# A change to a kernel

A Trainium2 kernel in raw Bass. Each change is traced through the code before it is run; then its result is given, and at the end why.

## The inputs

From the reference program:

~~~python
kernel_name = 'mk_seq_preln_d2_jaxref_r8_64d589'
~~~

The reference program's inputs, by name, type and shape:

~~~text
L0_attn_x: float32 [4, 1024, 128]
L0_attn_q_heads: float32 [128, 128]
L0_attn_k_heads: float32 [128, 128]
L0_attn_v_heads: float32 [128, 128]
L0_attn_output_proj: float32 [128, 128]
L0_ffn_Wfc_s: float32 [128, 512]
L0_ffn_bfc_s: float32 [512]
L0_ffn_Wproj_s: float32 [512, 128]
L0_ffn_bproj_s: float32 [128]
L0_ffn_Wr: float32 [128, 8]
L0_ffn_Wfc: float32 [8, 128, 512]
L0_ffn_bfc: float32 [8, 512]
L0_ffn_Wproj: float32 [8, 512, 128]
L0_ffn_bproj: float32 [8, 128]
L1_attn_Wq: float32 [128, 16, 64]
L1_attn_Wkv_down: float32 [128, 32]
L1_attn_Wk_up: float32 [32, 16, 64]
L1_attn_Wv_up: float32 [32, 16, 64]
L1_attn_Wout: float32 [16, 64, 128]
L1_ffn_gate_w: float32 [16, 128]
L1_ffn_expert_bias: float32 [16]
L1_ffn_w_gate: float32 [16, 128, 128]
L1_ffn_w_up: float32 [16, 128, 128]
L1_ffn_w_down: float32 [16, 128, 128]
L1_ffn_shared_gate_w: float32 [128, 128]
L1_ffn_shared_up_w: float32 [128, 128]
L1_ffn_shared_down_w: float32 [128, 128]
~~~

## The kernel

This version passes the check below. Parts that the changes do not touch are left out, as marked.

~~~python
from contextlib import ExitStack
import concourse.bass as bass
from concourse import mybir
F32 = mybir.dt.float32
F32R = mybir.dt.float32r
BF16 = mybir.dt.bfloat16
ALU = mybir.AluOpType
ACT = mybir.ActivationFunctionType
AXX = mybir.AxisListType.X
P = 128
D = 128
BATCH, SEQ = 4, 1024
TOK = BATCH * SEQ
TILES = TOK // P
ST = 512
NST = TOK // ST
TPS = ST // P
TPB = SEQ // P
HEADS = 16
# ... lines 20 to 22 left out
def lin(g, a, c):
    u, par = g
    return u * (2 * a) + (par * a + c)
def rounds(eng, n):
    yield 0
    with eng.Fori(1, n) as u:
        yield u
def wait_past(eng, sem, value):
    if not isinstance(value, int) or value > 0:
        eng.wait_ge(sem, value)
class Shared:
    def __init__(self, nc, ctx):
        self.nc, self.ctx = nc, ctx
        sb = lambda n, s, d: ctx.enter_context(nc.sbuf_tensor(n, s, d))
        self.ident, self.ident_bf = sb("ident", [P, P], F32), sb("ident_bf", [P, P], BF16)
        self.mask_q, self.mask_k = sb("mask_q", [P, P], BF16), sb("mask_k", [P, P], BF16)
# ... lines 39 to 41 left out
    def sem(self, name):
        return self.ctx.enter_context(self.nc.semaphore(name))
def causal_pieces():
    full, partial = [], []
    for j in range(TPB):
        for half in range(SEQ // ST):
            q0, q1 = max(j * P, half * ST), (half + 1) * ST
            if q0 < q1:
                (full if q1 - q0 == ST else partial).append((j, q0, q1))
    pieces = [[seg] for seg in full]
    while partial:
        seg = partial.pop(0)
        mate = next(s for s in partial if s[2] - s[1] + seg[2] - seg[1] == ST)
        partial.remove(mate)
        pieces.append([seg, mate])
    return pieces
PIECES = causal_pieces()
NP = len(PIECES)
def ln_stats(k, name, load=None):
    nc, sem = k.nc, k.sem
    stats_done, combined, std_ready = sem(name + "_stats"), sem(name + "_comb"), sem(name + "_std")
    x_loaded = sem(name + "_xld")
    st = k.stats
    with nc.Block() as block:
# ... lines 66 to 70 left out
        def _(dve):
            if load is not None:
                dve.wait_ge(x_loaded, 16 * 2)
            with dve.Fori(0, TILES // 4) as u:
                for t in range(4):
                    last = nc.vector.bn_stats(st[:, bass.ds(u * 4 + t, 1), :].rearrange("p o s -> p (o s)"),
# ... lines 77 to 84 left out
            mean_e, m2_e, mean_o, m2_o = (st[:, :, i] for i in (1, 2, 4, 5))
            nc.vector.tensor_tensor(k.mean[:, :], mean_e, mean_o, ALU.add).then_inc(combined, 1)
            nc.vector.tensor_tensor(k.tmp[:, :], mean_e, mean_o, ALU.subtract).then_inc(combined, 1)
            nc.vector.tensor_tensor(k.rstd[:, :], m2_e, m2_o, ALU.add).then_inc(combined, 1)
# ... lines 89 to 93 left out
            link(nc.vector.scalar_tensor_tensor(k.rstd[:, :], k.tmp[:, :], D / 4.0, k.rstd[:, :], ALU.mult, ALU.add))
            link(nc.vector.tensor_scalar(k.rstd[:, :], k.rstd[:, :], 1.0 / D, EPS, ALU.mult, ALU.add))
            dve.wait_ge(std_ready, 1)
            link(nc.vector.reciprocal(k.rstd[:, :], k.rstd[:, :]))
# ... lines 98 to 104 left out
        last = nc_ts(k, xn[:, t, :], tile)
    last.then_inc(ready, 1)
def nc_ts(k, out, tile):
    one = bass.ds(tile, 1)
    return k.nc.vector.tensor_scalar(out, k.x[:, one, :].rearrange("p o d -> p (o d)"), k.mean[:, one], k.rstd[:, one],
                                     ALU.subtract, ALU.mult)
def project_0(k, w_q, w_k, w_v, scr_q, scr_k, scr_v):
    nc, sem = k.nc, k.sem
    VW = 9
    with ExitStack() as c:
        sb = lambda n, s, d: c.enter_context(nc.sbuf_tensor(n, s, d))
        pb = lambda n: c.enter_context(nc.psum_tensor(n, [P, ST], F32))
# ... lines 117 to 121 left out
        v1 = [sb(f"p0_v{i}", [P, TPS, HEADS, VW], F32) for i in range(2)]
# ... lines 123 to 125 left out
        loaded, ones, xn_ready, xT_done, xnT_ready = (sem("p0_" + n) for n in ("ld", "ones", "xn", "xT", "xnT"))
        q_done, k_done, v_done, hi_ready, lo_ready, v_ready = (sem("p0_" + n) for n in ("q", "k", "v", "hi", "lo", "vr"))
        stored = [sem(f"p0_st{i}") for i in range(2)]
        NSTORE = 8
        with nc.Block() as block:
            @block.sync
            def _(sp):
                for dst, src in ((wq, w_q), (wk, w_k), (wv, w_v)):
                    sp.dma_start(dst[:, :], src).then_inc(loaded, 16)
                for u in rounds(sp, NST // 2):
                    for par in range(2):
                        g = (u, par)
                        cols = slice(par * ST, (par + 1) * ST)
                        for n, scr in enumerate((scr_q, scr_k)):
# ... lines 140 to 169 left out
            def _(act):
                act.wait_ge(ones, 2)
                for u in rounds(act, NST // 2):
                    for par in range(2):
                        g = (u, par)
                        act.wait_ge(xT_done, lin(g, 1, 1))
                        nc.scalar.copy(xnT[par][:, :], xT_ps[par][:, :]).then_inc(xnT_ready, 1)
                        wait_past(act, stored[par], 16 * NSTORE * u)
                        for n, done in enumerate((q_done, k_done)):
                            act.wait_ge(done, lin(g, 1, 1))
                            nc.scalar.copy(hi[par][n][:, :], qk_ps[par][n][:, :]).then_inc(hi_ready, 1)
                        act.wait_ge(v_done, lin(g, 1, 1))
                        nc.scalar.copy(v1[par][:, :, :, 0:VW - 1],
                                       v_ps[par][:, :].rearrange("p (t h c) -> p t h c", t=TPS, h=HEADS)).then_inc(v_ready, 1)
            @block.tensor
            def _(pe):
                pe.wait_ge(loaded, 48)
                for u in rounds(pe, NST // 2):
                    for par in range(2):
                        g = (u, par)
                        pe.wait_ge(xn_ready, lin(g, 1, 1))
                        for t in range(TPS):
                            last = nc.tensor.transpose(xT_ps[par][:, t * P:(t + 1) * P], xn[par][:, t, :], k.ident[:, :])
                        last.then_inc(xT_done, 1)
                        pe.wait_ge(xnT_ready, lin(g, 1, 1))
                        wait_past(pe, lo_ready, 4 * u)
                        nc.tensor.matmul(qk_ps[par][0][:, :], wq[:, :], xnT[par][:, :], start=True, stop=True).then_inc(q_done, 1)
                        nc.tensor.matmul(qk_ps[par][1][:, :], wk[:, :], xnT[par][:, :], start=True, stop=True).then_inc(k_done, 1)
                        wait_past(pe, v_ready, 2 * u)
                        for t in range(TPS):
                            last = nc.tensor.matmul(v_ps[par][:, t * D:(t + 1) * D], xnT[par][:, t * P:(t + 1) * P], wv[:, :],
                                                    start=True, stop=True)
                        last.then_inc(v_done, 1)
def attention(k, name, HG, R, VD, scale, load_q, load_k, load_v, shared_k, out):
    nc, sem = k.nc, k.sem
    NG = BATCH * HEADS // HG
# ... lines 206 to 263 stand in the diff
            with eng.Fori(1, NG // 2 - 1) as u:
                step((u, 0))
# ... lines 266 to 275 stand in the diff
                def load_T(g):
# ... lines 277 to 353 stand in the diff
            @block.tensor
            def _(pe):
# ... lines 356 to 445 stand in the diff
    NC = NHG * GW // P
    with ExitStack() as c:
        sb = lambda n, s, d: c.enter_context(nc.sbuf_tensor(name + n, s, d))
        w = w_out
        stage = [sb(f"st{i}", [P, TPS, NHG * GW], F32) for i in range(2)]
        aT = [sb(f"aT{i}", [P, NC, ST], F32) for i in range(2)]
        aT_ps = [c.enter_context(nc.psum_tensor(name + f"aps{i}", [P, ST], F32)) for i in range(4)]
        y_ps = [c.enter_context(nc.psum_tensor(name + f"y{i}", [P, ST], F32)) for i in range(2)]
        staged, turned, aT_ready, y_ready, added = (sem(name + n) for n in ("sg", "tr", "aT", "y", "add"))
        with nc.Block() as block:
            @block.gpsimd
            def _(pool):
                for u in rounds(pool, NST // 2):
                    for par in range(2):
                        wait_past(pool, turned, u * (2 * NC))
                        for t in range(TPS):
                            last = nc.gpsimd.tensor_copy(
                                stage[par][:, t, :].rearrange("p (g c) -> p g c", g=NHG),
                                attn[:, bass.ds(u * NHG, NHG), par * TPS + t, :])
                            last.then_inc(staged, 1)
            @block.tensor
            def _(pe):
                for u in rounds(pe, NST // 2):
                    for par in range(2):
                        g = (u, par)
                        pe.wait_ge(staged, lin(g, TPS, TPS))
                        for n in range(NC):
# ... lines 473 to 477 left out
                            for t in range(TPS):
                                last = nc.tensor.transpose(aT_ps[m][:, t * P:(t + 1) * P], stage[par][:, t, n * P:(n + 1) * P],
                                                           k.ident[:, :])
# ... lines 481 to 489 left out
            def _(act):
                for u in rounds(act, NST // 2):
                    for par in range(2):
                        g = (u, par)
                        wait_past(act, y_ready, u * 2)
                        for n in range(NC):
                            act.wait_ge(turned, lin(g, NC, n + 1))
                            nc.scalar.copy(aT[par][:, n, :], aT_ps[(par * NC + n) % 4][:, :]).then_inc(aT_ready, 1)
            @block.vector
            def _(dve):
                for u in rounds(dve, NST // 2):
                    for par in range(2):
# ... lines 502 to 504 left out
                        nc.vector.tensor_tensor(rows, y_ps[par][:, :].rearrange("p (t d) -> p t d", t=TPS), rows,
                                                ALU.add).then_inc(added, 1)
def route(k, name, E, K, w_router, bias_row, xnT, gateT):
    nc, sem = k.nc, k.sem
# ... lines 509 to 511 left out
    with ExitStack() as c:
        sb = lambda n, s, d: c.enter_context(nc.sbuf_tensor(name + n, s, d))
        pb = lambda n: c.enter_context(nc.psum_tensor(name + n, [P, ST], F32))
        wr = sb("wr", [P, E], F32)
        bias = sb("bias", [P, E], F32)
        held = sb("held", [P, 1], F32)
# ... lines 518 to 531 left out
        loaded, filled, xn_ready, xT_done, xs_ready, x_kept = (sem(name + n) for n in ("ld", "fl", "xn", "xT", "xs", "xk"))
        l_done, lg_ready, pr_ready, chain, g_done, g_kept, gt_ready = (
            sem(name + n) for n in ("l", "lg", "pr", "ch", "gd", "gk", "gt"))
        with nc.Block() as block:
# ... lines 536 to 541 left out
            def _(pe):
                pe.wait_ge(loaded, LOADED)
                def gates(g):
                    pe.wait_ge(gt_ready, lin(g, 1, 1))
                    for t in range(TPS):
                        last = nc.tensor.transpose(g_ps[g[1]][0:2 * E, t * P:(t + 1) * P],
                                                   gt[g[1]][:, t, :, :].rearrange("p a e -> p (a e)"), k.ident[:, :])
                    last.then_inc(g_done, 1)
                for u in rounds(pe, NST // 2):
                    for par in range(2):
                        g = (u, par)
                        pe.wait_ge(xn_ready, lin(g, 1, 1))
                        for t in range(TPS):
                            last = nc.tensor.transpose(xT_ps[par][:, t * P:(t + 1) * P], xn[par][:, t, :], k.ident[:, :])
# ... lines 556 to 563 left out
            def _(act):
                for u in rounds(act, NST // 2):
                    for par in range(2):
# ... lines 567 to 569 left out
                        nc.scalar.copy(xs[par][:, :], xT_ps[par][:, :]).then_inc(xs_ready, 1)
# ... lines 571 to 576 left out
                        nc.scalar.copy(gateT[:, bass.ds(lin(g, ST, 0), ST)], g_ps[par][0:2 * E, :]).then_inc(g_kept, 1)
# ... lines 578 to 588 left out
            def _(dve):
# ... lines 590 to 593 left out
                def steps(u, par, per):
                    g = (u, par)
                    def link(ins):
                        count[0] += 1
                        ins.then_inc(chain, 1)
                        dve.wait_ge(chain, u * per + count[0])
                    def hold():
                        nc.vector.memset(held[:, :], 0.0)
                    normalise(k, dve, xn[par], g, xn_ready)
                    logits = l_ps[par][:, 0:TPS * E].rearrange("p (t e) -> p t e", t=TPS)
                    wide = lambda a: a.unsqueeze(2).broadcast_to([P, TPS, E])
# ... lines 605 to 607 left out
                    if K == 2:
                        link(nc.vector.tensor_reduce(s, logits, AXX, ALU.max))
# ... lines 610 to 612 left out
                        for t in range(TPS):
                            n = nc.vector.max(srt[par][:, t, :], pr[par][:, t, 0:E])
                            n.then_inc(chain, 1)
                        count[0] += TPS
                        dve.wait_ge(chain, u * per + count[0])
                        link(nc.vector.tensor_copy(top[par][:, :, 0:K], srt[par][:, :, 0:K]))
                        values, chosen = pr[par], p
                    else:
                        nc.vector.tensor_copy(lg[par][:, :, :], logits).then_inc(lg_ready, 1)
                        dve.wait_ge(pr_ready, lin(g, 1, 1))
                        link(nc.vector.tensor_scalar(p, p, 1.0, None, ALU.add))
                        link(nc.vector.reciprocal(p, p))
                        link(nc.vector.tensor_tensor(sel[par][:, :, :], p, bias[:, :].unsqueeze(1).broadcast_to([P, TPS, E]), ALU.add))
                        hold()
                        for t in range(TPS):
                            nc.vector.max(top[par][:, t, :], sel[par][:, t, :]).then_inc(chain, 1)
                        count[0] += TPS
                        dve.wait_ge(chain, u * per + count[0])
                        values, chosen = sel[par], sel[par][:, :, :]
                    hold()
                    for t in range(TPS):
                        nc.vector.match_replace(rep[par][:, t, :], top[par][:, t, :], values[:, t, :], TAKEN).then_inc(chain, 1)
                    count[0] += TPS
                    dve.wait_ge(chain, u * per + count[0])
# ... lines 637 to 639 left out
                    link(nc.vector.tensor_reduce(s, r, AXX, ALU.add))
                    link(nc.vector.reciprocal(s, s))
# ... lines 642 to 654 left out
def moe_0(k, w_fc, b_fc, w_proj, b_proj, b_proj_s, xnT, gateT, sel):
    nc, sem = k.nc, k.sem
    E, NCH = 8, 4
    NE = E + 1
    NH = NE * NCH
    with ExitStack() as c:
        sb = lambda n, s, d: c.enter_context(nc.sbuf_tensor("m0_" + n, s, d))
        pb = lambda n: c.enter_context(nc.psum_tensor("m0_" + n, [P, ST], F32))
# ... lines 663 to 672 left out
        b_ps, t_ps = pb("b"), pb("t")
        loaded, split, fc_done, h_ready, y_done = (sem("m0_" + n) for n in ("ld", "sp", "fc", "h", "y"))
        gb_done, gb_ready, summed, turned, added = (sem("m0_" + n) for n in ("gd", "gb", "sum", "tr", "add"))
        NDVE = 1 + 2 * E
        with nc.Block() as block:
# ... lines 678 to 685 left out
            def _(pe):
                pe.wait_ge(loaded, 16 * (4 + 2 * NE))
                pe.wait_ge(split, 2)
                def supertile(g, u, par):
# ... lines 690 to 717 left out
                    for t in range(TPS):
                        last = nc.tensor.transpose(t_ps[:, t * P:(t + 1) * P], acc[par][:, t * P:(t + 1) * P], k.ident[:, :])
# ... lines 720 to 724 left out
            def _(act):
                act.wait_ge(loaded, 16 * (4 + 2 * NE))
                for u in rounds(act, NST // 2):
                    for par in range(2):
                        g = (u, par)
                        for n in range(NH):
# ... lines 731 to 734 left out
                            if ch == 0 and e:
                                wait_past(act, gb_done, lin(g, E, e))
                                wait_past(act, summed, lin(g, NDVE, 2 * (e - 2) if e >= 3 else 0))
                                nc.scalar.copy(gb[e % 2][:, :], b_ps[:, :]).then_inc(gb_ready, 1)
            @block.vector
            def _(dve):
# ... lines 741 to 744 left out
                def supertile(g, par):
                    n = 0
                    def step():
                        nonlocal n
                        n += 1
                        return lin(g, NDVE, n)
                    dve.wait_ge(y_done, lin(g, NE, 1))
                    wait_past(dve, turned, g[0] * 2)
                    nc.vector.tensor_scalar(acc[par][:, :], y_ps[0][:, :], bps[:, 0:1], None, ALU.add)\
# ... lines 754 to 756 left out
                    for e in range(1, NE):
# ... lines 758 to 760 left out
                        dve.wait_ge(summed, step())
                        nc.vector.tensor_tensor(acc[par][:, :], acc[par][:, :], prod[e % 2][:, :], ALU.add).then_inc(summed, 1)
                        dve.wait_ge(summed, step())
                    dve.wait_ge(turned, lin(g, 1, 1))
                    rows = k.x[:, bass.ds(lin(g, TPS, 0), TPS), :]
                    nc.vector.tensor_tensor(rows, t_ps[:, :].rearrange("p (t d) -> p t d", t=TPS), rows, ALU.add)\
# ... lines 767 to 770 left out
def absorb(k, w_qT, w_kT, w_vT, w_out, a_q, a_v):
    nc, sem = k.nc, k.sem
    HD, LD = 64, 32
    HPC = P // LD
    with ExitStack() as c:
        sb = lambda n, s: c.enter_context(nc.sbuf_tensor("ab_" + n, s, F32))
# ... lines 777 to 780 left out
        loaded, q_done, v_done, kept = (sem("ab_" + n) for n in ("ld", "q", "v", "kept"))
# ... lines 782 to 803 left out
def project_1(k, a_q, w_kv, scr_q, scr_k, scr_v):
    nc, sem = k.nc, k.sem
    LD = 32
    NC = HEADS * LD // P
    NT = NC + 1
    with ExitStack() as c:
        sb = lambda n, s, d: c.enter_context(nc.sbuf_tensor("p1_" + n, s, d))
        pb = lambda n: c.enter_context(nc.psum_tensor("p1_" + n, [P, ST], F32))
# ... lines 812 to 818 left out
        t_ps = [pb(f"t{i}") for i in range(NT)]
        v_ps = pb("v")
        loaded, ones, xn_ready, xT_done, xnT_ready, t_done, v_done, hi_ready, lo_ready, v_ready = (
            sem("p1_" + n) for n in ("ld", "ones", "xn", "xT", "xnT", "t", "v", "hi", "lo", "vr"))
        stored = [sem(f"p1_st{i}") for i in range(2)]
        NSTORE = 2 * NT + 1
        rows = [P] * NC + [LD]
        with nc.Block() as block:
# ... lines 827 to 849 left out
            def _(dve):
                for u in rounds(dve, NST // 2):
                    for par in range(2):
# ... lines 853 to 856 left out
                        for n in range(NT):
                            dve.wait_ge(hi_ready, lin(g, NT, n + 1))
                            nc.vector.tensor_tensor(lo[par][0:rows[n], n, :], t_ps[n][0:rows[n], :],
                                                    hi[par][0:rows[n], n, :].bitcast(F32), ALU.subtract).then_inc(lo_ready, 1)
            @block.scalar
            def _(act):
                act.wait_ge(ones, 2)
                for u in rounds(act, NST // 2):
                    for par in range(2):
                        g = (u, par)
                        act.wait_ge(xT_done, lin(g, 1, 1))
                        nc.scalar.copy(xnT[par][:, :], xT_ps[par][:, :]).then_inc(xnT_ready, 1)
                        wait_past(act, stored[par], u * (16 * NSTORE))
                        for n in range(NT):
                            act.wait_ge(t_done, lin(g, NT, n + 1))
                            nc.scalar.copy(hi[par][0:rows[n], n, :], t_ps[n][0:rows[n], :]).then_inc(hi_ready, 1)
                        act.wait_ge(v_done, lin(g, 1, 1))
                        nc.scalar.copy(v1[par][:, :, 0:LD], v_ps[:, 0:TPS * LD].rearrange("p (t c) -> p t c", t=TPS))\
                            .then_inc(v_ready, 1)
            @block.tensor
            def _(pe):
                pe.wait_ge(loaded, 16)
                for u in rounds(pe, NST // 2):
                    for par in range(2):
                        g = (u, par)
                        pe.wait_ge(xn_ready, lin(g, 1, 1))
                        for t in range(TPS):
                            last = nc.tensor.transpose(xT_ps[par][:, t * P:(t + 1) * P], xn[par][:, t, :], k.ident[:, :])
                        last.then_inc(xT_done, 1)
                        pe.wait_ge(xnT_ready, lin(g, 1, 1))
                        for n in range(NT):
                            wait_past(pe, lo_ready, lin(g, NT, 0) if n == NT - 1 else lin(g, NT, 0))
                            w = a_q[:, n * P:(n + 1) * P] if n < NC else wkv[:, :]
                            nc.tensor.matmul(t_ps[n][0:rows[n], :], w, xnT[par][:, :], start=True, stop=True).then_inc(t_done, 1)
# ... lines 891 to 895 left out
def moe_1(k, w_g, w_u, w_d, xnT, gateT, sel, out):
    nc, sem = k.nc, k.sem
    E = 16
    NE = E + 1
    with ExitStack() as c:
        sb = lambda n, s, d: c.enter_context(nc.sbuf_tensor("m1_" + n, s, d))
        pb = lambda n: c.enter_context(nc.psum_tensor("m1_" + n, [P, ST], F32))
# ... lines 903 to 910 left out
        b_ps, y_ps, t_ps = pb("b"), pb("y"), pb("t")
        loaded, g_done, u_done, gb_done, gb_ready, silu_ready, prod_ready, h_ready = (
            sem("m1_" + n) for n in ("ld", "g", "u", "gd", "gb", "si", "pr", "h"))
        y_done, y_kept, turned, added, stored = (sem("m1_" + n) for n in ("yd", "yk", "tr", "add", "st"))
        with nc.Block() as block:
            @block.sync
            def _(sp):
# ... lines 918 to 920 left out
                with sp.Fori(0, NST) as s:
# ... lines 922 to 926 left out
            def _(pe):
                pe.wait_ge(loaded, 48)
                def supertile(g, par):
# ... lines 930 to 951 left out
                    for t in range(TPS):
                        last = nc.tensor.transpose(t_ps[:, t * P:(t + 1) * P], y[par][:, t * P:(t + 1) * P], k.ident[:, :])
# ... lines 954 to 958 left out
            def _(act):
                for u in rounds(act, NST // 2):
                    for par in range(2):
                        g = (u, par)
                        for e in range(NE):
# ... lines 964 to 966 left out
                            if e < E:
                                act.wait_ge(gb_done, lin(g, E, e + 1))
                                wait_past(act, h_ready, lin(g, NE, max(e - 1, 0)))
                                nc.scalar.copy(gb[e % 2][:, :], b_ps[:, :]).then_inc(gb_ready, 1)
                        act.wait_ge(y_done, lin(g, 1, 1))
                        wait_past(act, turned, u * 2)
                        nc.scalar.copy(y[par][:, :], y_ps[:, :]).then_inc(y_kept, 1)
            @block.vector
            def _(dve):
                for u in rounds(dve, NST // 2):
                    for par in range(2):
# ... lines 978 to 994 left out
                        nc.vector.tensor_tensor(rows, t_ps[:, :].rearrange("p (t d) -> p t d", t=TPS), rows, ALU.add)\
                            .then_inc(added, 1)
def constants(k, sel0, sel1):
    nc, sem = k.nc, k.sem
    made, cast = sem("c_made"), sem("c_cast")
    with ExitStack() as c:
        raw = [c.enter_context(nc.sbuf_tensor(f"c_sel{n}", [s.shape[0], s.shape[1], P], F32)) for n, s in enumerate((sel0, sel1))]
        with nc.Block() as block:
            @block.gpsimd
            def _(pool):
# ... lines 1005 to 1011 left out
                for t in (k.ident, k.ident_bf):
                    nc.gpsimd.affine_select(out=t[:, :], in_=t[:, :], compare_op=ALU.not_equal, fill=1.0, base=0,
                                            pattern=[[-1, P]], channel_multiplier=1).then_inc(made, 1)
                nc.gpsimd.affine_select(out=k.mask_q[:, :], in_=k.mask_q[:, :], compare_op=ALU.is_ge, fill=MASKED, base=0,
                                        pattern=[[-1, P]], channel_multiplier=1).then_inc(made, 1)
                nc.gpsimd.affine_select(out=k.mask_k[:, :], in_=k.mask_k[:, :], compare_op=ALU.is_ge, fill=MASKED, base=0,
                                        pattern=[[1, P]], channel_multiplier=-1).then_inc(made, 1)
                n += 4
                for t in raw:
                    E = t.shape[1]
                    for part in range(2):
                        pool.wait_ge(made, n)
                        nc.gpsimd.affine_select(out=t[:, :, :], in_=t[:, :, :], compare_op=ALU.not_equal, fill=1.0, base=-part * E,
                                                pattern=[[-1, E], [0, P]], channel_multiplier=1).then_inc(made, 1)
# ... lines 1026 to 1031 left out
def transformer(nc, a, out):
    scr = lambda n, s: nc.dram_tensor(n, s, F32, kind="Internal").ap()
    q0, k0 = (scr(n, [2, BATCH, P, SEQ]) for n in ("scr_q0", "scr_k0"))
    v0 = scr("scr_v0", [BATCH, 4, P, TPB, 36])
    q1, k1 = scr("scr_q1", [2, BATCH, 512, SEQ]), scr("scr_k1", [2, BATCH, 32, SEQ])
    v1 = scr("scr_v1", [BATCH, P, TPB, 33])
    def split_rows(scr, HG, R, parts):
        def load(sp, tile, g, s):
            for n, part in enumerate(parts):
                src = scr[part].rearrange("b c n -> (b c) n")[bass.ds(lin(g, HG * R, 0), HG * R), :]
                sp.dma_start(tile[n * R:(n + 1) * R, :, :].bitcast(F32), src.rearrange("(h r) n -> r h n", h=HG)).then_inc(s, 16)
# ... lines 1043 to 1062 left out
        sb = lambda c, n, s, d=F32: c.enter_context(nc.sbuf_tensor(n, s, d))
# ... lines 1064 to 1094 left out
def load_weights(k, name, dst, src):
    loaded = k.sem(name)
# ... lines 1097 to 1130 left out
~~~

## The check

Each version is built for the chip and then run in the instruction-level simulator with its race detector on. The run must end, and the outputs must be finite and agree with the reference within bounds. A version can fail by a data race, a semaphore race, a deadlock, NaN or inf, wrong values, a read of memory that it has not written, or a refusal by the build. The simulator fills memory that was never written with NaN and refuses most reads of bytes that still belong to an earlier tile. The race detector takes semaphore waits and drains, with what follows from them, as order. Queue order serves between TensorE's matmuls and transposes, except in the row-tile case below; on another engine it does not order a compute instruction's write after an earlier compute instruction's read, whatever the distance. It also counts as data races, when nothing orders them, two engines on one PSUM bank and 32-partition quadrant, reads included; two matmuls from different row tiles of one tiling mode into one bank and quadrant; and two Pool instructions in which different Q7 cores both read or both write the same 16 partitions, the cores being counted from each operand's start partition. A wait on an engine's compute instruction covers its earlier compute instructions. Most reads of SBUF or PSUM bytes last written under another tensor's name are refused, padding included.

## Change 1, to the kernel above

~~~diff
--- before.py
+++ after.py
@@ -206,58 +206,72 @@
     CT = P // HG
     VW = VD + 1
     MROW = 96
-    KROWS = MROW
     KH = 1 if shared_k else HG
+    KI = (lambda h: 0) if shared_k else (lambda h: h)
     NSLOT = NP * HG
     NLOAD = 6
-    per_head = [[("S", h, i) for i in reversed(range(TPB))] for h in range(HG)]
-    base_units = []
+    LEAD = 6
+    DIAGONALS = [[(off, seg) for off, seg in zip((0, p[0][2] - p[0][1]), p) if seg[1] == seg[0] * P] for p in PIECES]
+    NDIAG = [sum(1 + len(d) for d in DIAGONALS[:p + 1] if d) for p in range(NP)]
+    PER_MASK = NDIAG[-1]
+    chain = []
     for h in range(HG):
-        base_units += per_head[h][:1]
-        if h:
-            base_units.append(("m", h - 1, 0))
-        base_units += per_head[h][1:]
-    base_units.append(("m", HG - 1, 0))
-    with_out = base_units[:4] + [("o", 0, 0)] + base_units[4:]
+        blocks = [("S", h, i) for i in reversed(range(TPB))]
+        chain += blocks[:1] + ([("m", h - 1, 0)] if h else []) + blocks[1:]
+    chain.append(("m", HG - 1, 0))
+    S_ORDER = {u: n for n, u in enumerate(x for x in chain if x[0] == "S")}
+    NU = len(chain)
+    start_units = [(*x, 0) for x in chain] + [(*x, 1) for x in chain[:LEAD]]
+    own = [(*x, 1) for x in chain[LEAD:]]
+    base_units = own + [(*x, 2) for x in chain[:LEAD]]
+    OUT_AT = 4
+    with_out = base_units[:OUT_AT] + [("o", 0, 0, -1)] + base_units[OUT_AT:]
     with ExitStack() as c:
         sb = lambda n, s, d: c.enter_context(nc.sbuf_tensor(name + n, s, d))
         qS = [sb(f"qS{i}", [P, HG, SEQ], F32R) for i in range(2)]
         kS = [sb(f"kS{i}", [P, KH, SEQ], F32R) for i in range(2)]
         qT = [sb(f"qT{i}", [P, HG, SEQ], F32R) for i in range(2)]
         kT = [sb(f"kT{i}", [P, KH, SEQ], F32R) for i in range(2)]
-        vst = [sb(f"v{i}", [P, TPB, HG if not shared_k else 1, VW], F32) for i in range(2)]
+        vst = [sb(f"v{i}", [P, TPB, KH, VW], F32) for i in range(2)]
         prob = [sb(f"p{i}", [P, HG, ST], F32) for i in range(2)]
         mneg = [sb(f"m{i}", [P, HG, TPB], F32) for i in range(2)]
+        mrow = [sb(f"mr{i}", [TPB, HG, P], F32R) for i in range(2)]
         osb = [sb(f"o{i}", [P, SEQ], F32) for i in range(2)]
         rec = [sb(f"rec{i}", [P, TPB, HG], F32) for i in range(2)]
         zero = sb("zero", [P, ST], BF16)
-        one = sb("one", [1, SEQ], F32)
+        held = sb("held", [P, NP], F32)
+        one = osb[0]
         s_ps = [c.enter_context(nc.psum_tensor(name + f"S{i}", [P, SEQ], F32)) for i in range(2)]
         t_ps = [c.enter_context(nc.psum_tensor(name + f"T{i}", [P, ST], F32)) for i in range(2)]
         o_ps = c.enter_context(nc.psum_tensor(name + "O", [P, SEQ], F32))
-        init, one_set, zeroed, unit_ready, red_done, mcopy_done, out_done = (
-            sem(name + n) for n in ("init", "one", "zd", "unit", "red", "mc", "out"))
-        st_ready, exp_done, pv_done, o_copied, rec_done = (sem(name + n) for n in ("st", "exp", "pv", "oc", "rec"))
+        init, one_set, unit_ready, red_done, mcopy_done, out_done = (
+            sem(name + n) for n in ("init", "one", "unit", "red", "mc", "out"))
+        st_ready, exp_done, masked, pv_done, o_copied, rec_done = (
+            sem(name + n) for n in ("st", "exp", "mask", "pv", "oc", "rec"))
         ldS = [sem(name + f"ldS{i}") for i in range(2)]
         ldT = [sem(name + f"ldT{i}") for i in range(2)]
-        def unit_base(g):
-            if isinstance(g[0], int) and lin(g, 1, 0) == 0:
-                return NP * HG
-            return lin(g, NP * HG + 1, NP * HG - 1)
-        def unit_slot(g):
-            n = g[1] if isinstance(g[0], int) and lin(g, 1, 0) == 0 else g[1] + 1
-            return n % 2
+        row_set = [[sem(name + f"row{i}{h}") for h in range(HG)] for i in range(2)]
         def after(g, n):
             u, par = g
             return (u + (par + n) // 2, (par + n) % 2)
-        def first(g):
-            return isinstance(g[0], int) and lin(g, 1, 0) == 0
-        def final(g):
-            return isinstance(g[0], int) and lin(g, 1, 0) == NG - 1
+        def at(g, step):
+            return isinstance(g[0], int) and lin(g, 1, 0) == step
+        def unit_base(g):
+            return NU + LEAD if at(g, 0) else lin(g, NU + 1, NU + LEAD - 1)
+        def unit_slot(g):
+            return (LEAD + (g[1] if at(g, 0) else g[1] + 1)) % 2
         def units_of(g):
-            if final(g):
-                return [("o", 0, 0)]
-            return base_units if first(g) else with_out
+            if at(g, NG - 1):
+                return [("o", 0, 0, -1)]
+            if at(g, NG - 2):
+                return own[:OUT_AT] + [("o", 0, 0, -1)] + own[OUT_AT:]
+            return base_units if at(g, 0) else with_out
+        def before(g):
+            units = start_units if at(g, 0) else own if at(g, NG - 1) else base_units
+            shift = 0 if at(g, 0) else -1
+            return [(x[0], x[1], x[2], x[3] + shift) for x in units[-2:]]
+        def beside(units, slot):
+            return range(min(slot, len(units)), min(slot + 1, len(units)) if slot < NSLOT - 1 else len(units))
         def main_steps(eng, step):
             step((0, 0))
             step((0, 1))
@@ -266,10 +280,11 @@
                 step((u, 1))
             step((NG // 2 - 1, 0))
             step((NG // 2 - 1, 1))
+        END = (NG // 2 - 1, 1)
         with nc.Block() as block:
             @block.sync
             def _(sp):
-                sp.wait_ge(init, 8)
+                sp.wait_ge(init, 2 * 4)
                 def load_S(g):
                     load_q(sp, qS[g[1]], g, ldS[g[1]])
                     load_k(sp, kS[g[1]], g, ldS[g[1]])
@@ -277,77 +292,98 @@
                     load_q(sp, qT[g[1]], g, ldT[g[1]])
                     load_k(sp, kT[g[1]], g, ldT[g[1]])
                     load_v(sp, vst[g[1]], g, ldT[g[1]])
+                def set_row(g, h):
+                    sp.wait_ge(mcopy_done, lin(g, HG, h + 1))
+                    sp.dma_start(qT[g[1]][MROW:MROW + 1, h, :].bitcast(F32),
+                                 mrow[g[1]][:, h, :].bitcast(F32)).then_inc(row_set[g[1]][h], 16)
+                def step(g):
+                    if not at(g, 0) and not at(g, NG - 1):
+                        sp.wait_ge(pv_done, lin(g, NP, 0))
+                        load_T(after(g, 1))
+                    if not at(g, NG - 2) and not at(g, NG - 1):
+                        sp.wait_ge(red_done, lin(g, TPB * HG, TPB * HG))
+                        load_S(after(g, 2))
+                    if not at(g, NG - 1):
+                        for h in range(HG):
+                            set_row(after(g, 1), h)
                 load_S((0, 0))
+                load_S((0, 1))
                 load_T((0, 0))
-                load_S((0, 1))
                 load_T((0, 1))
-                def next_loads(g):
-                    sp.wait_ge(red_done, lin(g, TPB * HG, TPB * HG))
-                    load_S(after(g, 2))
-                    sp.wait_ge(pv_done, lin(g, NP, NP))
-                    load_T(after(g, 2))
-                with sp.Fori(0, NG // 2 - 1) as u:
-                    next_loads((u, 0))
-                    next_loads((u, 1))
+                for h in range(HG):
+                    set_row((0, 0), h)
+                main_steps(sp, step)
             @block.gpsimd
             def _(pool):
                 for t in (*qS, *kS, *qT, *kT):
                     nc.gpsimd.memset(t[:, :, :].bitcast(F32), 0.0).then_inc(init, 1)
+                def step(g):
+                    for p in range(NP):
+                        if not DIAGONALS[p]:
+                            continue
+                        pool.wait_ge(exp_done, lin(g, NSLOT, (p + 1) * HG))
+                        nc.gpsimd.tensor_tensor(held[:, p:p + 1], k.ident[:, 0:1], k.ident[:, 0:1], ALU.add).then_inc(masked, 1)
+                        for off, _ in DIAGONALS[p]:
+                            block_ = prob[(g[1] + p) % 2][:, :, off:off + P]
+                            nc.gpsimd.affine_select(out=block_, in_=block_, compare_op=ALU.is_ge, fill=0.0, base=0,
+                                                    pattern=[[0, HG], [1, P]], channel_multiplier=-1).then_inc(masked, 1)
+                main_steps(pool, step)
             @block.vector
             def _(dve):
-                nc.vector.memset(one[:, :], 1.0).then_inc(one_set, 1)
+                nc.vector.memset(one[0:1, :], 1.0).then_inc(one_set, 1)
                 nc.vector.memset(zero[:, :], 0.0).then_inc(one_set, 1)
                 dve.wait_ge(one_set, 2)
-                dve.wait_ge(init, 8)
+                dve.wait_ge(init, 2 * 4)
                 for t in kT:
                     for h in range(KH):
                         nc.vector.tensor_copy(t[MROW:MROW + 1, h, :], one[0:1, :]).then_inc(one_set, 1)
-                def consume(units, base, slot, gS, gO):
-                    n_red = 0
-                    for n, (kind, h, i) in enumerate(units):
+                def consume(units, base, slot, g):
+                    for n, (kind, h, i, ahead) in enumerate(units):
                         if kind == "m":
                             continue
+                        _, par = after(g, ahead)
                         dve.wait_ge(unit_ready, base + (n + 1))
                         buf = s_ps[(slot + n) % 2]
                         if kind == "S":
-                            nc.vector.tensor_reduce(mneg[gS[1]][:, h, i:i + 1], buf[:, 0:(i + 1) * P], AXX, ALU.max,
+                            nc.vector.tensor_reduce(mneg[par][:, h, i:i + 1], buf[:, 0:(i + 1) * P], AXX, ALU.max,
                                                     negate=True).then_inc(red_done, 1)
                         else:
+                            gO = after(g, ahead)
                             o = buf[:, :].rearrange("p (i h c) -> p i h c", i=TPB, h=HG)
-                            nc.vector.reciprocal(rec[gO[1]][:, :, :], o[:, :, :, VD]).then_inc(rec_done, 1)
+                            nc.vector.reciprocal(rec[par][:, :, :], o[:, :, :, VD]).then_inc(rec_done, 1)
                             dve.wait_ge(rec_done, lin(gO, 1, 1))
                             nc.vector.tensor_tensor(
                                 out[:, bass.ds(lin(gO, 1, 0), 1), :, :].rearrange("p o i (h c) -> p (o i) h c", h=HG),
-                                o[:, :, :, 0:VD], rec[gO[1]][:, :, :].unsqueeze(3).broadcast_to([P, TPB, HG, VD]),
+                                o[:, :, :, 0:VD], rec[par][:, :, :].unsqueeze(3).broadcast_to([P, TPB, HG, VD]),
                                 ALU.mult).then_inc(out_done, 1)
-                consume(base_units, 0, 0, (0, 0), None)
-                def step(g):
-                    consume(units_of(g), unit_base(g), unit_slot(g), after(g, 1), after(g, -1) if not first(g) else None)
-                main_steps(dve, step)
-                consume([("o", 0, 0)], unit_base((NG // 2 - 1, 1)) + 1, unit_slot((NG // 2 - 1, 1)) + 1, None, (NG // 2 - 1, 1))
+                consume(start_units, 0, 0, (0, 0))
+                main_steps(dve, lambda g: consume(units_of(g), unit_base(g), unit_slot(g), g))
+                consume([("o", 0, 0, 0)], unit_base(END) + 1, unit_slot(END) + 1, END)
             @block.scalar
             def _(act):
-                def copy_max(base, slot, n, h, gS):
+                def copy_max(base, slot, n, g, h):
                     act.wait_ge(unit_ready, base + (n + 1))
-                    nc.scalar.copy(qT[gS[1]][MROW:MROW + 1, h, :], s_ps[(slot + n) % 2][0:1, :]).then_inc(mcopy_done, 1)
-                act.wait_ge(init, 8)
-                for n, (kind, h, i) in enumerate(base_units):
+                    nc.scalar.copy(mrow[g[1]][:, h, :], s_ps[(slot + n) % 2][0:TPB, 0:P]).then_inc(mcopy_done, 1)
+                for n, (kind, h, _, ahead) in enumerate(start_units):
                     if kind == "m":
-                        copy_max(0, 0, n, h, (0, 0))
+                        copy_max(0, 0, n, (0, 0), h)
                 def step(g):
                     units = units_of(g)
                     for p in range(NP):
                         for h in range(HG):
                             slot = p * HG + h
                             act.wait_ge(st_ready, lin(g, NSLOT, slot + 1))
-                            if h == 0 and not (first(g) and p < 2):
+                            if h == 0 and not (at(g, 0) and p < 2):
                                 act.wait_ge(pv_done, lin(g, NP, p - 1))
                             nc.scalar.activation(prob[(g[1] + p) % 2][:, h, :], t_ps[slot % 2][:, :], ACT.Exp, scale=scale)\
                                 .then_inc(exp_done, 1)
-                            todo = units[slot:slot + 1] if slot < NSLOT - 1 else units[slot:]
-                            for n, (kind, hm, _) in enumerate(todo):
+                            for n in beside(units, slot):
+                                kind, hm, _, ahead = units[n]
                                 if kind == "m":
-                                    copy_max(unit_base(g), unit_slot(g), slot + n, hm, after(g, 1))
+                                    gm = after(g, ahead)
+                                    if not at(gm, 1):
+                                        act.wait_ge(row_set[gm[1]][hm], gm[0] * 16)
+                                    copy_max(unit_base(g), unit_slot(g), n, gm, hm)
                     act.wait_ge(pv_done, lin(g, NP, NP))
                     nc.scalar.copy(osb[g[1]][:, :], o_ps[:, :]).then_inc(o_copied, 1)
                 main_steps(act, step)
@@ -356,90 +392,81 @@
                 pe.wait_ge(one_set, 2 + 2 * KH)
                 for b in range(SEQ // ST):
                     nc.tensor.matmul(o_ps[:, b * ST:(b + 1) * ST], zero[:, 0:P], zero[:, :], start=True, stop=True)
-                def unit(units, base, slot, n, gS, gO, before):
-                    kind, h, i = units[n]
-                    prev = units[n - 2] if n >= 2 else before[n] if before else None
+                def unit(units, last_units, base, slot, n, g):
+                    kind, h, i, ahead = units[n]
+                    gU = after(g, ahead)
+                    prev = units[n - 2] if n >= 2 else last_units[n] if last_units else None
                     if prev is not None:
-                        back = 0 if n >= 2 else 1
+                        gP = after(g, prev[3])
                         if prev[0] == "S":
-                            order = [x for x in base_units if x[0] == "S"].index(prev)
-                            pe.wait_ge(red_done, lin(gS, TPB * HG, order + 1 - back * TPB * HG))
+                            pe.wait_ge(red_done, lin(gP, TPB * HG, S_ORDER[prev[:3]] + 1))
                         elif prev[0] == "m":
-                            pe.wait_ge(mcopy_done, lin(gS, HG, prev[1] + 1 - back * HG))
+                            pe.wait_ge(mcopy_done, lin(gP, HG, prev[1] + 1))
                         else:
-                            pe.wait_ge(out_done, lin(gO, 1, 1))
+                            pe.wait_ge(out_done, lin(gP, 1, 1))
                     buf = s_ps[(slot + n) % 2]
                     if kind == "S":
-                        if n == 0:
-                            pe.wait_ge(ldS[gS[1]], 16 * NLOAD + gS[0] * (16 * NLOAD))
+                        if (h, i) == (0, TPB - 1):
+                            pe.wait_ge(ldS[gU[1]], gU[0] * (16 * NLOAD) + 16 * NLOAD)
                         w = (i + 1) * P
-                        q = qS[gS[1]][0:KROWS, h, i * P:(i + 1) * P]
+                        q = qS[gU[1]][0:MROW, h, i * P:(i + 1) * P]
                         for c0 in range(0, w, ST):
                             c1 = min(c0 + ST, w)
-                            nc.tensor.matmul(buf[:, c0:c1], q, kS[gS[1]][0:KROWS, 0 if shared_k else h, c0:c1],
-                                             start=True, stop=c1 < w)
+                            nc.tensor.matmul(buf[:, c0:c1], q, kS[gU[1]][0:MROW, KI(h), c0:c1], start=True, stop=c1 < w)
                         last = nc.tensor.matmul(buf[:, i * P:w], k.ident_bf[:, :], k.mask_q[:, :], start=False, stop=True)
                     elif kind == "m":
-                        done = [x for x in base_units if x[0] == "S"].index(("S", h, 0)) + 1
-                        pe.wait_ge(red_done, lin(gS, TPB * HG, done))
+                        pe.wait_ge(red_done, lin(gU, TPB * HG, S_ORDER[("S", h, 0)] + 1))
+                        last = nc.tensor.transpose(buf[0:TPB, 0:P], mneg[gU[1]][:, h, :], k.ident[:, :])
+                    else:
+                        pe.wait_ge(o_copied, lin(gU, 1, 1))
                         for b in range(TPB):
-                            last = nc.tensor.transpose(buf[0:1, b * P:(b + 1) * P], mneg[gS[1]][:, h, b:b + 1], k.ident[:, :])
-                    else:
-                        pe.wait_ge(o_copied, lin(gO, 1, 1))
-                        for b in range(TPB):
-                            last = nc.tensor.transpose(buf[:, b * P:(b + 1) * P], osb[gO[1]][:, b * P:(b + 1) * P], k.ident[:, :])
+                            last = nc.tensor.transpose(buf[:, b * P:(b + 1) * P], osb[gU[1]][:, b * P:(b + 1) * P], k.ident[:, :])
                     last.then_inc(unit_ready, 1)
-                for n in range(len(base_units)):
-                    unit(base_units, 0, 0, n, (0, 0), None, None)
+                for n in range(len(start_units)):
+                    unit(start_units, None, 0, 0, n, (0, 0))
                 order = [seg for piece in PIECES for seg in piece]
                 opens = {b: next(s for s in order if s[1] // ST == b) for b in range(SEQ // ST)}
                 closes = {b: [s for s in order if s[1] // ST == b][-1] for b in range(SEQ // ST)}
                 def values(g, p):
-                    pe.wait_ge(exp_done, lin(g, NSLOT, (p + 1) * HG))
-                    if p == 0 and not first(g):
-                        wait_past(pe, o_copied, lin(g, 1, 0))
+                    if DIAGONALS[p]:
+                        pe.wait_ge(masked, lin(g, PER_MASK, NDIAG[p]))
+                    else:
+                        pe.wait_ge(exp_done, lin(g, NSLOT, (p + 1) * HG))
+                    if p == 0 and not at(g, 0):
+                        pe.wait_ge(o_copied, lin(g, 1, 0))
                     off = 0
                     for seg in PIECES[p]:
                         j, q0, q1 = seg
                         for h in range(HG):
-                            last = nc.tensor.matmul(
-                                o_ps[h * CT:h * CT + VW, q0:q1], vst[g[1]][:, j, 0 if shared_k else h, :],
-                                prob[(g[1] + p) % 2][:, h, off:off + q1 - q0],
-                                start=opens[q0 // ST] == seg, stop=closes[q0 // ST] == seg)
+                            last = nc.tensor.matmul(o_ps[h * CT:h * CT + VW, q0:q1], vst[g[1]][:, j, KI(h), :],
+                                                    prob[(g[1] + p) % 2][:, h, off:off + q1 - q0],
+                                                    start=opens[q0 // ST] == seg, stop=closes[q0 // ST] == seg)
                         off += q1 - q0
                     last.then_inc(pv_done, 1)
                 def step(g):
                     units = units_of(g)
-                    gS, gO = after(g, 1), after(g, -1) if not first(g) else None
-                    pe.wait_ge(ldT[g[1]], 16 * (NLOAD + 1) + g[0] * (16 * (NLOAD + 1)))
+                    pe.wait_ge(ldT[g[1]], g[0] * (16 * (NLOAD + 1)) + 16 * (NLOAD + 1))
                     for p in range(NP):
                         for h in range(HG):
                             slot = p * HG + h
                             if p == 0:
-                                pe.wait_ge(mcopy_done, lin(g, HG, h + 1))
-                            if not (first(g) and slot < 2):
+                                pe.wait_ge(row_set[g[1]][h], g[0] * 16 + 16)
+                            if not (at(g, 0) and slot < 2):
                                 pe.wait_ge(exp_done, lin(g, NSLOT, slot - 1))
-                            buf, off = t_ps[slot % 2], 0
+                            off = 0
                             for j, q0, q1 in PIECES[p]:
-                                diagonal = q0 == j * P
-                                last = nc.tensor.matmul(buf[:, off:off + q1 - q0],
-                                                        kT[g[1]][0:MROW + 1, 0 if shared_k else h, j * P:(j + 1) * P],
-                                                        qT[g[1]][0:MROW + 1, h, q0:q1], start=True, stop=not diagonal)
-                                if diagonal:
-                                    last = nc.tensor.matmul(buf[:, off:off + P], k.ident_bf[:, :], k.mask_k[:, :],
-                                                            start=False, stop=True)
+                                last = nc.tensor.matmul(t_ps[slot % 2][:, off:off + q1 - q0],
+                                                        kT[g[1]][0:MROW + 1, KI(h), j * P:(j + 1) * P],
+                                                        qT[g[1]][0:MROW + 1, h, q0:q1], start=True, stop=True)
                                 off += q1 - q0
                             last.then_inc(st_ready, 1)
-                            todo = range(slot, slot + 1) if slot < NSLOT - 1 else range(slot, len(units))
-                            for n in todo:
-                                if n < len(units):
-                                    unit(units, unit_base(g), unit_slot(g), n, gS, gO, base_units[-2:])
+                            for n in beside(units, slot):
+                                unit(units, before(g), unit_base(g), unit_slot(g), n, g)
                         if p:
                             values(g, p - 1)
                     values(g, NP - 1)
                 main_steps(pe, step)
-                g = (NG // 2 - 1, 1)
-                unit([("m", 0, 0), ("m", 0, 0), ("o", 0, 0)][2:], 0, unit_slot(g) + 1, 0, None, g, None)
+                unit([("o", 0, 0, 0)], None, 0, unit_slot(END) + 1, 0, END)
 def project_out(k, name, attn, w_out, NHG):
     nc, sem = k.nc, k.sem
     GW = attn.shape[3]
~~~

### Trace

1. The diff, in order.
   - Constants: `KROWS` goes, while `KI`, `LEAD = 6`, `DIAGONALS`, `NDIAG`, `PER_MASK`, `chain`, `start_units`, `own` and a new `base_units` come in. Units gain a fourth field, `ahead`.
   - Buffers: `mrow` [8, HG, 128] x2 and `held` are added. `one` becomes `osb[0]`.
   - Semaphores: `masked` and `row_set` are added, `zeroed` is dropped.
   - Helpers: `at`, `unit_base`, `unit_slot`, `units_of`, `before`, `beside`.
   - SP: loads are reordered and a DMA copies `mrow` to row 96 of `qT`.
   - Pool: masks `prob` in place after exp.
   - DVE: `consume` reads `ahead`.
   - ACT: `copy_max` writes `mrow`.
   - PE: units run up to two groups ahead, `mask_k` matmuls go, and waits move to `masked` and `row_set`.

2. Constants. The full pieces are (0,0,512), (0,512,1024) and j=1..4 at 512..1024, six in all. The partial ones pair as (1,3), (2,6), (5,7), so NP = 9. The v0 scratch width 36 with VW = 9 gives HG = 4 in layer 0. There NSLOT = 36, `chain` has 4*(8+1) = 36 entries, and NU = 36. For HG = 2, both are 18.

3. Mask counts. Diagonal pieces are p0 (one), p5 (one), and p6, p7, p8 (two each). `NDIAG` reads 2,2,2,2,2,4,7,10,13, so `PER_MASK` = 13. Pool issues one `held` write plus one select per diagonal, 2+2+3+3+3 = 13 per group, which matches `lin(g, PER_MASK, NDIAG[p])`. The pattern q - k >= 0 keeps causal entries with keys on partitions. All operands are in SBUF and start at partition 0, so the Q7 split is constant.

4. Can ACT overwrite `prob` while Pool or PE uses it? At group g, p=0, ACT waits `pv_done` at 9g-1, which is piece 7 of the former group. That piece used buffer (par_prev+7)%2, the one now reused. PE issued that piece's matmuls after `masked` where diagonal, and otherwise after `exp_done`. The reuse is ordered.

5. `one = osb[0]`: DVE writes row 0 and copies it into `kT` row 96. PE waits `one_set` at 2 + 2*KH, and ACT first writes `osb[0]` after `pv_done` of group 0, which follows from PE. Closed.

6. Row 96. ACT writes `mrow[par][:, h, :]`, SP waits `mcopy_done` at `lin(g, HG, h + 1)`, then DMAs 8x128 elements to 1x1024 in block order, and PE waits `row_set` at u*16+16. Each (par, h) semaphore has one DMA in flight. Before rewriting `mrow`, ACT waits `row_set` >= u*16; for group 2 that is 16, the DMA of group 0. Group 1 skips, being first. For `qT` reuse, SP waits `pv_done` at 9g before loading group g+1, so the old readers in g-1 are finished. Whether a [1,1024] destination takes an [8,128] source is not shown; the element counts agree.

7. S loads. `load_S(after(g, 2))` waits `red_done` for all of group g. PE waits `ldS` at (h,i) = (0,7), at u*96+96. At step 0, six units of group 2 come last in `base_units`, and SP has issued that load before blocking on `set_row` of group 1. No cycle there.

8. T banks. PE waits `exp_done` up to slot-1 before reusing `t_ps[slot%2]`, and NSLOT is even. The second `start=True` in a two-segment bank clears bits but not data, as the Trainium skill's PSUM page states, and the first segment does not accumulate afterwards. Closed.

9. Now the `unit_ready` numbers, layer 0. `start_units` has 36+6 = 42 entries. `unit_base` of group 0 is `NU + LEAD` = 42. Group 0 issues `base_units`: 30 of `own` plus 6, or 36, bringing the count to 78. `unit_base` of group 1 is 37 + 41 = 78, which agrees. Group 1 issues `with_out`, 37, giving 115. Group 2: 74 + 41 = 115, which agrees.

10. What is the count at the end? At NG-2, `units_of` returns `own[:OUT_AT] + [("o", 0, 0, -1)] + own[OUT_AT:]`, only 30 + 1 = 31 units, because no group NG exists to lead into. `unit_base` has no case for that: at NG-1 it yields (NG-1)*37 + 41, as though NG-2 had issued 37. Does anything else add the missing 6? `last.then_inc(unit_ready, 1)` inside `unit` is the only increment, one per unit.

11. Totals: 42 + 36 + 37*(NG-3) + 31 + 1 (step NG-1) + 1 (final `unit`) = 37*NG. With NG = 4*16/4 = 16, that is 592. In step NG-1 DVE executes `dve.wait_ge(unit_ready, base + (n + 1))` with base = 15*37 + 41 = 596 and n = 0, so it needs 597. The final `consume` needs 598. For HG = 2 the same sum gives 19*NG available against 19*NG + 5 wanted.

12. Is the `at` test live there? `main_steps` passes `(NG // 2 - 1, 0)` with an integer, so `at(g, NG - 2)` is true and the short list is taken on PE, ACT and DVE alike. The units of NG-2 themselves carry correct numbers, base 559 to 590. Only the two closing waits are too high. PE never waits on the out_done of these two, so it issues all 592 and finishes, while DVE stands at 597 and the block's end cannot be reached.

13. Remaining spots: slot parity survives since 6 is even. `before` at NG-1 picks the last two of `own`, shifted to group NG-1, so PE's waits there can be met. The final unit's buffer last held the `m` unit, whose copy is implied by `row_set`. SBUF growth is `mrow` plus `held` against the removed `one`, near zero.

14. Weighing: the buffer handoffs close, and the DMA's shape pair is the only build uncertainty. The `unit_ready` shortfall of five is arithmetic and independent of schedule. The forecast is that the first attention call hangs, with DVE waiting for 597 while 592 is the final value.

Verdict before the run: it deadlocks (chance of passing: 3 in 100).

### Result

The version deadlocked.

~~~text
DeadlockException: Deadlock detected!
simulate(): machine quiescent with 9 timeline(s) still parked — deadlock:
  The program has branches, so an instruction said to be still to come may never run.
  Core 0: DVE is stuck at I-1603 (Reciprocal, kernel.py:353): a0unit (Sem121) is 592 and must be >= 597. Everything found on this core that adds to it has run; PE I-4426 (Matmult, kernel.py:423) is the last in program order.
  Core 0: ACT is stuck at I-4433 (EventSemaphore, just after kernel.py:388): barrier_Pool_Activation_PE_DVE_SP_release (Sem97) is 0 and must be >= 1. PL I-4442 (EventSemaphore) would add 4, but comes 1 instruction after I-4441, where PL is stuck; 13 more instructions would add to it.
  Core 0: SP is stuck at I-4439 (EventSemaphore, just before kernel.py:1127): barrier_Pool_Activation_PE_DVE_SP_release (Sem97) is 0 and must be >= 1. PL I-4442 (EventSemaphore) would add 4, but comes 1 instruction after I-4441, where PL is stuck; 13 more instructions would add to it.
  Core 0: PL is stuck at I-4441 (EventSemaphore, just after kernel.py:328): barrier_Pool_Activation_PE_DVE_SP_gather (Sem96) is 3 and must be >= 4. DVE I-4436 (Drain, just after kernel.py:355) would add 1, but comes 5 instructions after I-1603, where
~~~

## Trying a fix

Step 10 found it, with totals in steps 11 and 12. The message's 592 and 597 are `a0unit` and DVE's wait. `unit_base` at NG-1 needs `LEAD` taken off, giving 590. Patching it there also corrects the closing `consume`, which adds 1 to `unit_base(END)`, in both attention calls.

~~~diff
--- before.py
+++ after.py
@@ -258,4 +258,6 @@
             return isinstance(g[0], int) and lin(g, 1, 0) == step
         def unit_base(g):
+            if at(g, NG - 1):
+                return lin(g, NU + 1, NU - 1)
             return NU + LEAD if at(g, 0) else lin(g, NU + 1, NU + LEAD - 1)
         def unit_slot(g):
~~~

DVE's last two waits become 591 and 592, the numbers of the last two units; with HG = 2 they become 19*NG - 1 and 19*NG. Since `LEAD` is even, `unit_slot` still picks the right buffers. No buffer or semaphore is added. The risk left is a fault the hang hid: the second attention call with HG = 2, or values after the Pool masking. The printed handoffs recount cleanly, so a pass is likely. Chance of passing: 85 in 100.

The patched version passed the check.

The pass confirms the count: DVE's waits for the two closing units can now be met in both attention calls, and no fault that the hang hid turned up in the check. The patched version was not run on a chip. The patch cures the fault. It corrects a wait value, adds no order and gives up no part of the change; the six-unit lead and the Pool masking stay. No other printed place needs mending.

## Why change 1 failed

The deciding rule comes from the code: a `wait_ge` can be met only if enough increments exist. Before the change, step NG-1 alone among the closing steps issued a shortened list, and the closing `consume` allowed for it with `unit_base(...) + 1`. Every earlier base followed lists that its formula counted, step 0's without an `o` unit included. A chip would hang as well; the Trainium skill's page on debugging hangs lists unsatisfiable semaphore waits among the usual causes.

The trace in hindsight. Steps 10 to 12 decided it, and step 9 supplied the matching earlier bases; these recount correctly.

Step 11's figure for the final `consume` and its sum for HG = 2 recount correctly but were not reached in the failing run. Step 6 left open whether the [1,1024] destination takes the [8,128] source. The patched version leaves that DMA alone and passed, so the doubt is settled for the check. The HG = 4 that step 2 inferred from the scratch shapes is borne out by 592 = 37*16.

To carry over. When a software pipeline runs further ahead and its last steps issue shorter unit lists, sum the increments through the final steps and compare them with each closed-form wait base after the shortened step.
